# A change to a kernel

A Trainium2 kernel in Tile. Each change is traced through the code before it is run; then its result is given, and at the end why.

## The inputs

From the reference program:

~~~python
kernel_name = 'mk_sandwich_d1_jaxref_r8_140a74'
~~~

The reference program's inputs, by name, type and shape:

~~~text
L0_attn_x: float32 [2, 1024, 128]
L0_attn_wq: float32 [128, 1024]
L0_attn_wk_down: float32 [128, 64]
L0_attn_wv_down: float32 [128, 64]
L0_attn_wk_up: float32 [32, 128]
L0_attn_wv_up: float32 [32, 128]
L0_attn_wo: float32 [1024, 128]
L0_ffn_gate_weight: float32 [32, 128]
L0_ffn_gate_bias: float32 [32]
L0_ffn_w_gate: float32 [32, 128, 64]
L0_ffn_w_up: float32 [32, 128, 64]
L0_ffn_w_down: float32 [32, 64, 128]
L0_ffn_shared_w_gate: float32 [128, 64]
L0_ffn_shared_w_up: float32 [128, 64]
L0_ffn_shared_w_down: float32 [64, 128]
L0_ffn_anchor_w_gate: float32 [16, 128, 32]
L0_ffn_anchor_w_up: float32 [16, 128, 32]
L0_ffn_anchor_w_down: float32 [16, 32, 128]
~~~

## The kernel

This version passes the check below. Parts that the changes do not touch are left out, as marked.

~~~python
import itertools
from contextlib import ExitStack
import concourse.bass as bass
import concourse.tile as tile
from concourse import mybir
from concourse.bass import ts
from concourse.masks import make_identity
from concourse._compat import with_exitstack
F32 = mybir.dt.float32
BF16 = mybir.dt.bfloat16
AF = mybir.ActivationFunctionType
ALU = mybir.AluOpType
AX = mybir.AxisListType
PSUM = bass.MemoryType.PSUM
P = 128
EPS = 1e-5
BIG = 3.0e38
EXP_LN = "natural_log_exp_and_others"
HALF = 1.5e38
@with_exitstack
def attn_moe_block(
    ctx: ExitStack,
# ... lines 23 to 42 left out
):
    nc = tc.nc
    B, T, D = x.shape
    NT = T // P
    QC = 256
    TQ = QC // P
    NQ = T // QC
    BC = 512
    NB = T // BC
    TB = BC // P
    NH = wq.shape[1] // P
    L = wk_up.shape[0]
    G = wk_down.shape[1] // L
    R = NH // G
    scale = float(P) ** -0.5
    E, _, MI = w_gate.shape
    A, _, AI = anchor_w_gate.shape
    SI = shared_w_gate.shape[1]
    NG, TOPG, TOPK = 4, 2, 6
    EG = E // NG
    EC = P // MI
    AC = P // AI
    EH, AH = EG // EC, A // NG // AC
    NC = EH + AH
    GW = EG + A // NG
    assert AH == 1 and EG * MI == EH * P and GW * NG == E + A
    SL = 256
    JL = SL // P
    parts = [(b, t, TB) for b in range(B) for t in range(0, NT, TB)]
    NTS = TB * len(parts)
    NS = TOPG * NTS * P // SL + NG - 1
    full_after = [-(-(TOPG * n * TB * P - NG * (SL - 1)) // SL) for n in (2, 3)]
    ROW = D + E + A + NG
    const = ctx.enter_context(tc.tile_pool(name="const", bufs=1))
    work = ctx.enter_context(tc.tile_pool(name="work", bufs=2))
    small = ctx.enter_context(tc.tile_pool(name="small", bufs=2))
    psum = ctx.enter_context(tc.tile_pool(name="psum", bufs=1, space=PSUM))
    def bank(name, dtype=F32):
        return psum.tile([P, 2048 // mybir.dt.size(dtype)], dtype, tag="s", name=name, bufs=7)
    def acc(name):
        return psum.tile([P, 512], F32, tag="o", name=name, bufs=1)
    x_sb = [const.tile([P, NT, D], F32, name=f"x{b}") for b in range(B)]
    xr = [x[b].rearrange("(t p) d -> p t d", p=P) for b in range(B)]
    wq_sb = work.tile([P, NH, P], F32, tag="wide", name="wq_sb", bufs=3)
    wkup_sb = const.tile([L, P], F32, name="wkup_sb")
    wvup_sb = const.tile([L, P], F32, name="wvup_sb")
    wkd_sb = const.tile([P, G, L], F32, name="wkd_sb")
    wvd_sb = const.tile([P, G * L], F32, name="wvd_sb")
    wo_sb = const.tile([P, NH, D], F32, name="wo_sb")
    gw_sb = const.tile([E, D], F32, name="gw_sb")
    bias_sb = const.tile([P, E], F32, name="bias_sb")
    half = NT // 2
    nc.sync.dma_start(out=x_sb[0][:, 0:half, :], in_=xr[0][:, 0:half, :])
    nc.scalar.dma_start(out=wkup_sb, in_=wk_up)
# ... lines 97 to 101 left out
    nc.sync.dma_start(out=wkd_sb, in_=wk_down.rearrange("d (g l) -> d g l", l=L))
    nc.sync.dma_start(out=x_sb[0][:, half:NT, :], in_=xr[0][:, half:NT, :])
    nc.sync.dma_start(out=wvd_sb, in_=wv_down)
    nc.sync.dma_start(out=wvup_sb, in_=wv_up)
# ... lines 106 to 109 left out
    dram = ctx.enter_context(tc.tile_pool(name="dram", bufs=1, space=bass.MemoryType.DRAM))
    wgu = dram.tile([NG, P, 2, NC * P], F32, name="wgu")
# ... lines 112 to 119 left out
                in_=aw[ts(g, AC), :, :].rearrange("a h i -> h a i"),
            )
    wd_sb = const.tile([P, NG * NC, D], F32, name="wd_sb")
    for g in range(NG):
        nc.sync.dma_start(
            out=wd_sb[:, g * NC : g * NC + EH, :],
            in_=w_down[ts(g, EG), :, :].rearrange("(c e) i h -> (e i) c h", e=EC),
        )
        nc.sync.dma_start(
            out=wd_sb[:, g * NC + EH, :], in_=anchor_w_down[ts(g, AC), :, :].rearrange("a i h -> (a i) h")
        )
    sgu_sb = const.tile([P, 2 * SI], F32, name="sgu_sb")
    nc.sync.dma_start(out=sgu_sb[:, 0:SI], in_=shared_w_gate)
    nc.sync.dma_start(out=sgu_sb[:, SI : 2 * SI], in_=shared_w_up)
    swd_sb = const.tile([2 * SI, D], F32, name="swd_sb")
    nc.sync.dma_start(out=swd_sb[SI : 2 * SI, :], in_=shared_w_down)
    placed = dram.tile([NS * SL, ROW], F32, name="placed")
    results = dram.tile([NTS * P * TOPG + NS * SL, D], F32, name="results")
    cw_slots = [dram.tile([E + A, SL], F32, name=f"cw_slot{i}") for i in range(NS)]
    nc.scalar.preload_act_table_set(EXP_LN)
    ones = const.tile([P, P], BF16, name="ones")
    nc.gpsimd.memset(ones, 1.0)
    ident = const.tile([P, P], F32, name="ident")
    make_identity(nc, ident)
    minus_half = const.tile([P, 1], F32, name="minus_half")
    nc.gpsimd.memset(minus_half, -0.5)
    ident_bf = const.tile([P, P], BF16, name="ident_bf")
    nc.gpsimd.tensor_copy(ident_bf, ident)
    later = const.tile([P, P], BF16, name="later")
    nc.gpsimd.memset(later, 0.0)
    nc.gpsimd.affine_select(
        out=later, in_=later, compare_op=ALU.is_ge, fill=-BIG, base=0,
        pattern=[[-1, P]], channel_multiplier=1,
    )
    NU = G * NQ
    neg_parts = []
    for i in range(3):
        t = const.tile([P, TQ, R, L], BF16, name=f"parts{i}")
        nc.gpsimd.memset(t, 0.0)
        neg_parts.append(t)
    rep = const.tile([P, L], F32, name="rep")
    nc.gpsimd.tensor_tensor(rep, ident[:, 0:L], ident[:, L : 2 * L], ALU.add)
    for k in range(2, P // L):
        nc.gpsimd.tensor_tensor(rep, rep, ident[:, k * L : (k + 1) * L], ALU.add)
    ones32 = const.tile([P, L], F32, name="ones32")
    nc.gpsimd.memset(ones32, 1.0)
    before = const.tile([P, P], BF16, name="before")
    nc.gpsimd.memset(before, 1.0)
    nc.gpsimd.affine_select(
        out=before, in_=before, compare_op=ALU.is_ge, fill=0.0, base=-1,
        pattern=[[1, P]], channel_multiplier=-1,
    )
    number = const.tile([1, NS], F32, name="number")
    for i in range(NS):
        nc.gpsimd.memset(number[:, i : i + 1], float(i))
    zero = const.tile([P, D + E + A], F32, name="zero")
    nc.gpsimd.memset(zero, 0.0)
    spare_i, spare = (
        work.tile([P, JL * ROW], dtype, tag="got", name=name, bufs=3)[:, 0 : NS * JL * NG].rearrange(
            "p (k g) -> p k g", g=NG
        )
        for dtype, name in ((mybir.dt.int32, "spare_i"), (F32, "spare"))
    )
    nc.gpsimd.iota(
        spare_i, [[P, NS * JL], [0, NG]], base=NTS * P * TOPG, channel_multiplier=1
    )
    nc.gpsimd.tensor_copy(spare, spare_i)
    step_by = const.tile([1, len(parts), NG], F32, name="step_by")
    nc.gpsimd.memset(step_by, 1.0)
    nc.gpsimd.memset(step_by[:, :, 0:1], float(1 - NG))
    nc.gpsimd.memset(step_by[:, 0:1, 0:1], 0.0)
    step_by = step_by.rearrange("p k g -> p (k g)")
    by_place = placed.rearrange("(k p) c -> p k c", p=P)
    nc.sync.dma_start(
        out=by_place[:, :, 0 : D + E + A],
        in_=zero.unsqueeze(1).to_broadcast([P, NS * JL, D + E + A]),
    )
    nc.sync.dma_start(out=by_place[:, :, D + E + A : ROW], in_=spare)
    token_i = const.tile([P, NTS], mybir.dt.int32, name="token_i")
    nc.gpsimd.iota(token_i, [[TOPG * P, NTS]], base=0, channel_multiplier=TOPG)
    token_row = const.tile([P, NTS], F32, name="token_row")
    nc.gpsimd.tensor_copy(token_row, token_i)
    E_ = mybir.EngineType
    ctx.enter_context(tc.manual_schedule(engines={E_.PE, E_.DVE, E_.Activation, E_.Pool, E_.SP}))
    loaded = [EXP_LN]
    def tables(name):
        if name != loaded[0]:
            nc.scalar.preload_act_table_set(name)
            loaded[0] = name
    side, ends, moves = [], [], []
    wakes, now = {}, 0
    HOP = 2
    def tick():
        nonlocal now
        now += 1
        for queue in (ends, moves, side):
            for piece in list(queue):
                if wakes.get(piece, 0) > now:
                    continue
                gap = next(piece, queue)
                if gap is queue:
                    queue.remove(piece)
                elif gap != 0:
                    wakes[piece] = now + (gap or 1)
                    break
    upT = const.tile([P, 2 * L + E], F32, name="upT")
    wkupT, wvupT, gwT = upT[:, 0:L], upT[:, L : 2 * L], upT[:, 2 * L : 2 * L + E]
    aq = const.tile([P, G, R * L], F32, name="aq")
    ao = const.tile([P, G, D], F32, name="ao")
    wkr = const.tile([P, G, R, L], F32, name="wkr")
    def fold_queries():
        pt = bank("pt_up")
        nc.tensor.transpose(pt[:, 0:L], wkup_sb, ident[0:L, 0:L])
        nc.vector.tensor_copy(wkupT, pt[:, 0:L])
        wqT = work.tile([P, NH, P], F32, tag="wide", name="wqT", bufs=3)
        for g in range(G):
            heads = range(g * R, (g + 1) * R)
            pt = bank("pt_wq")
            for i, h in enumerate(heads):
                nc.tensor.transpose(pt[:, ts(i, P)], wq_sb[:, h, :], ident)
            nc.scalar.copy(wqT[:, g * R : (g + 1) * R, :].rearrange("p h d -> p (h d)"), pt)
            yield
        for g in range(G):
            pa = bank("pa")
            for i in range(R):
                nc.tensor.matmul(
                    pa[:, ts(i, L)], lhsT=wqT[:, g * R + i, :], rhs=wkupT, start=True, stop=True
                )
            nc.scalar.mul(aq[:, g, :], pa[:, 0 : R * L], scale)
            yield
    def awake(n):
        idle = bank("idle")
        for _ in range(n):
            nc.tensor.matmul(
                idle, lhsT=ones, rhs=ones.unsqueeze(1).to_broadcast([P, 4, P]),
                start=True, stop=True,
            )
    def fold_values():
        pt = bank("pt_up2")
        nc.tensor.transpose(pt[:, 0:L], wvup_sb, ident[0:L, 0:L])
        nc.tensor.transpose(pt[:, L : L + E], gw_sb, ident[0:E, 0:E])
        nc.scalar.copy(upT[:, L : 2 * L + E], pt[:, 0 : L + E])
        yield
        pa = bank("pao")
        for g in range(G):
            for r in range(R):
                nc.tensor.matmul(
                    pa[ts(r, L), ts(g, D)], lhsT=wvupT, rhs=wo_sb[:, g * R + r, :],
                    start=True, stop=True,
                )
        nc.scalar.copy(ao.rearrange("p g c -> p (g c)"), pa[:, 0 : G * D])
        yield
    class Norm:
        def __init__(self, n, name):
            self.n = n
            for k, shape in (("st", [P, n, 6]), ("mv", [P, n, 2]), ("v", [P, n]), ("r0", [P, n]), ("t", [P, n]),
                             ("rs", [P, n]), ("nb", [P, n])):
                setattr(self, k, small.tile(shape, F32, tag=f"{k}{n}", name=f"{k}_{name}", bufs=3))
            self.var = self.mv[:, :, 1]
        def stats(self, srcs, first=0):
            for i, s in enumerate(srcs, first):
                nc.vector.bn_stats(self.st[:, i, :], s)
            for i in range(first, first + len(srcs)):
                nc.vector.bn_aggr(self.mv[:, i, :], self.st[:, i, :])
        def root(self):
            eng, v, t, r0 = nc.gpsimd, self.v, self.t, self.r0
            eng.tensor_scalar(v, self.var, EPS, None, ALU.add)
            eng.tensor_tensor(r0, v, minus_half.to_broadcast([P, self.n]), ALU.pow)
            eng.tensor_tensor(t, r0, r0, ALU.mult)
            eng.tensor_tensor(t, t, v, ALU.mult)
            eng.tensor_scalar(t, t, -0.5, 1.5, ALU.mult, ALU.add)
            eng.tensor_tensor(self.rs, r0, t, ALU.mult)
            eng.tensor_tensor(t, self.mv[:, :, 0], self.rs, ALU.mult)
            eng.tensor_scalar(self.nb, t, -1.0, None, ALU.mult)
        def apply(self, dst, src, i):
            nc.vector.tensor_scalar(
                dst, src, self.mv[:, i, 0:1], self.rs[:, i : i + 1], ALU.subtract, ALU.mult
            )
        def apply_act(self, dst, src, i):
            nc.scalar.activation(
                dst, src, AF.Identity, bias=self.nb[:, i : i + 1], scale=self.rs[:, i : i + 1]
            )
    def transposed(src, dst, name):
        pt = bank(f"pt_{name}")
        for i in range(4):
            nc.tensor.transpose(pt[:, ts(i, P)], src[:, i, :], ident)
        nc.scalar.copy(dst, pt)
    qkv = []
    for b in range(B):
        qT = work.tile([P, G, T], F32, tag="qT", name=f"qT{b}", bufs=2)
        kT = work.tile([P, G, T], F32, tag="kT", name=f"kT{b}", bufs=2)
        v = work.tile([P, NT, G * L], F32, tag="v", name=f"v{b}", bufs=2)
        qkv.append((qT, kT, v))
    projected = {}
    def project(b, c):
        qT, kT, v = qkv[b]
        xn = work.tile([P, TB, D], F32, tag="xn", name=f"xn{b}{c}", bufs=4)
        tiles = range(c * TB, (c + 1) * TB)
        norm = Norm(TB, f"in{b}{c}")
        norm.stats([x_sb[b][:, t, :] for t in tiles])
        yield b * HOP or 1
        norm.root()
        yield b * HOP or 1
        for i, t in enumerate(tiles):
            (norm.apply_act if b else norm.apply)(xn[:, i, :], x_sb[b][:, t, :], i)
        yield b * HOP or 1
        xnT = work.tile([P, BC], F32, tag="xnT", name=f"xnT{b}{c}")
        transposed(xn, xnT, f"xn{b}{c}")
        yield b * HOP or 1
        for g in range(G):
            for w, dst in (
                (wkr[:, g, :, :].rearrange("p r l -> p (r l)"), kT), (aq[:, g, :], qT),
            ):
                pp = bank(f"pp{b}")
                nc.tensor.matmul(pp, lhsT=w, rhs=xnT, start=True, stop=True)
                nc.scalar.copy(dst[:, g, ts(c, BC)], pp)
            projected[b, c] = g
            yield
        pv = bank(f"pvl{b}")
        for i in range(TB):
            nc.tensor.matmul(
                pv[:, ts(i, G * L)], lhsT=xnT[:, ts(i, P)], rhs=wvd_sb, start=True, stop=True
            )
        nc.scalar.copy(
            v[:, c * TB : (c + 1) * TB, :].rearrange("p t c -> p (t c)"), pv[:, 0 : TB * G * L]
        )
        projected[b, c] = G
        yield
# ... lines 348 to 353 left out
    def segments(q):
        tiles = [(j, (q * TQ + j + 1) * P) for j in range(TQ)]
        found = [[(j, 0, min(n, BC))] for j, n in tiles]
        found += [[(j, BC, n)] for j, n in tiles if n > BC]
        found.sort(key=lambda part: part[0][1] - part[0][2])
        while len(found) > q + 1:
            found[-2:] = [found[-2] + found[-1]]
        assert all(sum(k1 - k0 for _, k0, k1 in part) <= BC for part in found)
        return found
    def maxima(u):
        b, g, q = u
        qT, kT, _ = qkv[b]
        nm = small.tile([P, 2, TQ, R], F32, tag="nm", name=f"nm{b}{g}{q}", bufs=4)
        for i, part in enumerate(segments(q)):
            banks = [bank(f"sm{b}{g}{q}{i}") for _ in range(R)]
            at = 0
            ends = []
            for j, k0, k1 in part:
                qt = q * TQ + j
                for r in range(R):
                    nc.tensor.matmul(
                        banks[r][:, at : at + k1 - k0], lhsT=qT[ts(r, L), g, ts(qt, P)],
                        rhs=kT[ts(r, L), g, k0:k1], start=(at == 0), stop=False,
                        skip_group_check=True,
                    )
                at += k1 - k0
                if k1 == (qt + 1) * P:
                    ends.append(at)
            for r in range(R):
                for end in ends:
                    nc.tensor.matmul(
                        banks[r][:, end - P : end], lhsT=ident_bf, rhs=later, start=False,
                        stop=True, skip_group_check=True,
                    )
            for r in range(R):
                at = 0
                for j, k0, k1 in part:
                    nc.vector.tensor_reduce(
                        nm[:, k0 // BC, j, r : r + 1], banks[r][:, at : at + k1 - k0], AX.X,
                        ALU.max, negate=True,
                    )
                    at += k1 - k0
            if i == q:
                if (q + 1) * QC > BC:
                    nc.vector.tensor_tensor(nm[:, 0, :, :], nm[:, 0, :, :], nm[:, 1, :, :], ALU.min)
                split(u, nm[:, 0, :, :])
            yield
    def split(u, m0):
        parts = neg_parts[units.index(u) % len(neg_parts)]
        for k in range(3):
            part = parts[:, :, :, k]
            nc.gpsimd.tensor_copy(part, m0)
            if k < 2:
                nc.gpsimd.tensor_tensor(m0, m0, part, ALU.subtract)
    def turn(u):
        b, g, q = u
        parts = neg_parts[units.index(u) % len(neg_parts)]
        pt = bank(f"pm{b}{g}{q}", BF16)
        for i, j in enumerate((*range(TQ), TQ - 1)):
            nc.tensor.transpose(
                pt[:, ts(i, P)], parts[:, j, :, :].rearrange("p r l -> p (r l)"), ident_bf
            )
        mT = work.tile([P, QC + P], BF16, tag="mT", name=f"mT{b}{g}{q}", bufs=6)
        nc.vector.tensor_copy(mT, pt[:, 0 : QC + P])
        negT[u] = mT
    def pieces(u, s):
        if s < u[2]:
            return [(2 * s, 0, 0, QC), (2 * s + 1, QC, 0, QC)]
        return [(2 * s, 0, 0, QC), (2 * s + 1, QC, P, P)]
    def numerators(u, s):
        b, g, q = u
        qT, kT, _ = qkv[b]
        banks = [bank(f"s{b}{g}{q}{s}") for _ in range(R)]
        for i, (kt, at, lo, n) in enumerate(pieces(u, s)):
            for r in range(R):
                rows = ts(r, L)
                nc.tensor.matmul(
                    banks[r][:, at : at + n], lhsT=kT[rows, g, ts(kt, P)],
                    rhs=qT[rows, g, q * QC + lo : q * QC + lo + n], start=(i == 0), stop=False,
                    skip_group_check=True,
                )
        mT = negT[u]
        m = at + n
        for r in range(R):
            rows = ts(r, L)
            if s < q:
                less = mT[rows, 0:QC].unsqueeze(1).to_broadcast([L, 2, QC])
                dst = banks[r].rearrange("p (i c) -> p i c", c=QC)
            else:
                less, dst = mT[rows, :], banks[r][:, 0:m]
            nc.tensor.matmul(
                dst, lhsT=ones[rows, :], rhs=less, start=False, stop=True, skip_group_check=True
            )
        tables(EXP_LN)
        pr = work.tile([P, R, 2 * QC], F32, tag="wide", name=f"pr{b}{g}{q}{s}", bufs=3)
        for r in range(R):
            nc.scalar.activation(pr[:, r, 0:m], banks[r][:, 0:m], AF.Exp)
        if s == q:
            own = pr.rearrange("p r (i c) -> p r i c", c=QC)[:, :, :, 0:P]
            nc.gpsimd.affine_select(
                out=own, in_=own, compare_op=ALU.is_ge, fill=0.0, base=0,
                pattern=[[0, R], [0, 2], [1, P]], channel_multiplier=-1,
            )
        return pr
    ot = {}
    def values(u, s, pr, o):
        b, g, _ = u
        for kt, at, lo, n in pieces(u, s):
            for r in range(R):
                nc.tensor.matmul(
                    o[ts(r, L), lo : lo + n], lhsT=qkv[b][2][:, kt, ts(g, L)],
                    rhs=pr[:, r, at : at + n],
                    start=(kt == 0), stop=False, skip_group_check=True,
                )
    def sums(u, s, pr, o):
        for kt, at, lo, n in pieces(u, s):
            for r in range(R):
                nc.tensor.matmul(
                    o[ts(r, L), QC + lo : QC + lo + n], lhsT=ones32,
                    rhs=pr[:, r, at : at + n], start=False, stop=True, skip_group_check=True,
                )
        b, g, q = u
        if s == q:
            t = work.tile([P, 2 * QC], F32, tag="raw", name=f"raw{b}{g}{q}", bufs=3)
            nc.scalar.copy(t, o)
            ends.append(normalized(u, t))
    def normalized(u, t):
        b, g, q = u
        own, total = t[:, 0:QC], t[:, QC : 2 * QC]
        r = work.tile([P, QC], F32, tag="rsum", name=f"rsum{b}{g}{q}", bufs=2)
        tables(EXP_LN)
        nc.scalar.activation(r, total, AF.Ln)
        nc.scalar.activation(r, r, AF.Exp, scale=-1.0)
        yield HOP
        ot[u] = work.tile([P, QC], F32, tag="ot", name=f"ot{b}{g}{q}", bufs=NU + 2)
        nc.gpsimd.tensor_tensor(total, total, r, ALU.mult)
        nc.gpsimd.tensor_scalar(total, total, -1.0, 2.0, ALU.mult, ALU.add)
        nc.gpsimd.tensor_tensor(own, own, r, ALU.mult)
        nc.gpsimd.tensor_tensor(ot[u], total, own, ALU.mult)
        yield
    def attention():
        items = [(u, gen) for u in units for gen in [maxima(u)] for _ in range(u[2] + 1)]
        through = {u: i + 1 for i, (u, _) in enumerate(items)}
        need = [through[units[0]]]
        for k in range(1, len(steps)):
            ahead = steps[min(k if k < 4 else k + 1, len(steps) - 1)][0]
            need.append(max(need[-1], through[ahead]))
        done = 0
        turned = 0
        finished = 0
        def one_item():
            nonlocal done, finished
            u, gen = items[done]
            while projected.get((u[0], u[2] * QC // BC), -1) < u[1]:
                tick()
            assert units.index(u) < turned + len(neg_parts)
            next(gen)
            done += 1
            finished += through[u] == done
        def turn_ready(upto):
            nonlocal turned
            while turned < upto:
                turn(units[turned])
                turned += 1
        o = {}
        waiting = None
        def weigh(entry):
            u, s, pr = entry
            while projected.get((u[0], u[2] * QC // BC), -1) < G:
                tick()
            if s == 0:
                o[u] = acc(f"o{u[0]}{u[1]}{u[2]}")
            values(u, s, pr, o[u])
        for k, (u, s) in enumerate(steps):
            while done < need[k]:
                one_item()
                if k == 0:
                    tick()
                    awake(3)
            ready = finished
            turn_ready(units.index(u) + 1)
            pr = numerators(u, s)
            if k > 5:
                tick()
            if waiting:
                weigh(waiting)
            turn_ready(ready)
            tick()
            if done < len(items):
                one_item()
            if k > 5:
                tick()
            if waiting:
                sums(*waiting, o[waiting[0]])
            waiting = (u, s, pr)
            tick()
            if any(need[j] - done > j - k - 1 for j in range(k + 1, len(steps))):
                one_item()
                tick()
        weigh(waiting)
        sums(*waiting, o[waiting[0]])
    chosen = const.tile([P, NTS, NG], F32, name="chosen")
    preceded = const.tile([P, NTS, NG], F32, name="preceded")
    routed = set()
    hTs = {}
    rows = {}
    for b in range(B):
        hTs[b] = const.tile([P, T], F32, name=f"hT{b}")
    def route(s):
        b, t0, n = parts[s]
        name = f"{b}{t0}"
        while any((b, g, q) not in ot for g in range(G) for q in range(t0 // TQ, (t0 + n) // TQ)):
            yield 0
        yield HOP
        x1 = x_sb[b][:, t0 : t0 + n, :]
        tiles = range(n)
        norm = Norm(n, f"attn{name}")
        an = work.tile([P, n, D], F32, tag="xn", name=f"an{name}", bufs=4)
        po = bank(f"po{name}")
        for t in tiles:
            for g in range(G):
                nc.tensor.matmul(
                    po[:, ts(t, P)],
                    lhsT=ot[b, g, (t0 + t) // TQ][:, ts((t0 + t) % TQ, P)], rhs=ao[:, g, :],
                    start=(g == 0), stop=(g == G - 1),
                )
        yield
        nc.scalar.copy(an.rearrange("p t d -> p (t d)"), po)
        yield HOP
        norm.stats([an[:, t, :] for t in tiles])
        yield HOP
        norm.root()
        yield HOP
        for t in tiles:
            norm.apply_act(an[:, t, :], an[:, t, :], t)
        for t in (0, 2):
            part = x1[:, t : t + 2, :]
            nc.gpsimd.tensor_tensor(part, part, an[:, t : t + 2, :], ALU.add)
        yield HOP + 1
        norm = Norm(n, f"moe{name}")
        norm.stats([x1[:, t, :] for t in tiles])
        yield HOP
        norm.root()
        yield HOP
        row = rows[s] = const.tile([P, n, ROW], F32, name=f"rows{name}")
        h, cw = row[:, :, 0:D], row[:, :, D : D + E + A]
        for t in tiles:
            norm.apply_act(h[:, t, :], x1[:, t, :], t)
        yield HOP
        hT = hTs[b][:, t0 * P : (t0 + n) * P]
        pt = bank(f"pt_h{name}")
        for t in tiles:
            nc.tensor.transpose(pt[:, ts(t, P)], h[:, t, :], ident)
        yield
        nc.scalar.copy(hT, pt)
        yield HOP
        pl = bank(f"pl{name}")
        for t in tiles:
            nc.tensor.matmul(pl[:, ts(t, E)], lhsT=hT[:, ts(t, P)], rhs=gwT, start=True, stop=True)
        yield
        def scratch(kind, shape):
            return small.tile([P, n, *shape], F32, tag=kind, name=f"{kind}{name}", bufs=2)
        score = scratch("score", [E])
        flat = score.rearrange("p t e -> p (t e)")
        in_attention = loaded[0] == EXP_LN
        if in_attention:
            nc.scalar.activation(flat, pl[:, 0 : n * E], AF.Exp, scale=-1.0)
        else:
            loaded[0] = None
            nc.scalar.activation(flat, pl[:, 0 : n * E], AF.Sigmoid)
        yield HOP
# ... lines 625 to 651 left out
        gm = scratch("gm", [NG])
        own = chosen[:, s * TB : s * TB + n, :]
        nc.vector.tensor_tensor(own, grep[:, :, 0:NG], gs[:, :, 0:NG], ALU.not_equal)
        nc.vector.tensor_scalar(gm, own, -0.5, 2.0 * HALF, ALU.add, ALU.mult)
        nc.vector.tensor_tensor(
            ms[:, :, 0:E].rearrange("p t (g e) -> p t g e", e=EG),
# ... lines 658 to 702 left out
        yield
        own = chosen[:, s * TB : s * TB + n, :]
        below = preceded[:, s * TB : s * TB + n, :]
        nc.gpsimd.memset(below[:, :, 0:1], 0.0)
        for g in range(1, NG):
            nc.gpsimd.tensor_tensor(
                below[:, :, g : g + 1], below[:, :, g - 1 : g], own[:, :, g - 1 : g], ALU.add
            )
        nc.gpsimd.tensor_tensor(
            row[:, :, D + E + A : ROW], below,
            token_row[:, s * TB : s * TB + n].unsqueeze(2).to_broadcast([P, n, NG]), ALU.add,
        )
        routed.add(("weights", s))
        yield
    place_of = const.tile([P, TOPG, NTS], mybir.dt.uint32, name="place_of")
    starts = const.tile([P, len(parts), NG], F32, name="starts")
    base = const.tile([P, NG], F32, name="base")
    taken = const.tile([P, NG], F32, name="taken")
    nslots = const.tile([P, 1], F32, name="nslots")
    between = small.tile([P, 1], F32, tag="between", name="between", bufs=1)
    NK = 24
    key = const.tile([1, NK], F32, name="key")
# ... lines 725 to 728 left out
    def tiny(name, shape, dtype=F32):
        return small.tile(shape, dtype, tag=name, name=name, bufs=1)
    def place(s):
        while ("weights", s) not in routed or s and ("places", s - 1) not in routed:
            yield 0
        own = chosen[:, s * TB : (s + 1) * TB, :]
        mb = tiny("mb", [P, TB, NG], BF16)
        nc.gpsimd.tensor_copy(mb, own)
        yield HOP
        pp = bank(f"rank{s}")
# ... lines 739 to 751 left out
        yield HOP
        rank, total = rank[:, 0:TB, :], rank[:, TB, :]
        eng = nc.gpsimd
        free, rest, more, new, near, far, up = (
            tiny(k, [P, NG]) for k in ("free", "rest", "more", "new", "near", "far", "up")
        )
        eng.tensor_scalar(free, taken, -1.0, float(SL), ALU.mult, ALU.add)
        eng.tensor_tensor(rest, total, free, ALU.subtract)
        eng.tensor_scalar(more, rest, 0.0, None, ALU.is_gt)
        eng.tensor_scalar(new, rest, float(SL), None, ALU.is_gt)
# ... lines 762 to 776 left out
        eng.tensor_tensor(pos, pos, rank, ALU.add)
        eng.tensor_tensor(pos, pos, own, ALU.mult)
        pos2 = tiny("pos2", [P, TB, NG])
        eng.tensor_tensor(pos2, pos, preceded[:, s * TB : (s + 1) * TB, :], ALU.mult)
        eng.tensor_tensor(pos, pos, pos2, ALU.subtract)
        for k, p in enumerate((pos, pos2)):
            eng.tensor_tensor(p[:, :, 0:2], p[:, :, 0:2], p[:, :, 2:4], ALU.add)
            eng.tensor_tensor(p[:, :, 0], p[:, :, 0], p[:, :, 1], ALU.add)
            eng.tensor_copy(place_of[:, k, s * TB : (s + 1) * TB], p[:, :, 0])
        moves.append(move_rows(s))
        eng.tensor_tensor(up, start, new, ALU.add)
        eng.tensor_copy(nslots, up[:, NG - 1 : NG])
# ... lines 789 to 791 left out
        eng.tensor_tensor(base, base, up, ALU.add)
        eng.tensor_tensor(taken, taken, total, ALU.add)
        eng.tensor_scalar(new, new, float(SL), None, ALU.mult)
        eng.tensor_tensor(taken, taken, new, ALU.subtract)
        routed.add(("places", s))
        yield HOP
        if s:
            yield from ordered(s)
    def move_rows(s):
        yield HOP
        for k in range(TOPG):
            for t in range(TB):
# ... lines 804 to 813 left out
                yield 2
        routed.add(("moved", s))
    order = const.tile([1, NK], F32, name="order")
    def ordered(s):
        flag, slot = tiny("flag", [1, NK]), tiny("slot", [1, NG])
# ... lines 819 to 864 left out
        groups = const.tile([1, NS], mybir.dt.int32, name=f"groups{s}")
        nc.vector.tensor_copy(groups, group)
        if s < 3:
            slots = const.tile([1, NS], mybir.dt.int32, name=f"slots{s}")
            nc.vector.tensor_copy(slots, order[:, 0:NS])
        yield HOP
        def load(t, lo, hi, most, engines):
            _, found = nc.values_load_multi_w_load_instructions(
                t[0:1, lo:hi], engines=engines, min_val=0, max_val=most,
                skip_runtime_bounds_check_because="the tables hold slots and groups alone",
            )
            return dict(zip(range(lo, hi), found))
        some.groups.update(load(groups, *known, NG - 1, (E_.PE, E_.SP, E_.Pool)))
        if s < 3:
            some.slots.update(load(slots, known[0], known[1] if s == 1 else NS, NS - 1, (E_.SP,)))
        routed.add(("order", s))
    def weights(name, src):
        wb = work.tile([P, 2, NC * P], F32, tag="wb", name=f"wb{name}")
        nc.sync.dma_start(out=wb, in_=src)
        return wb
    def spread_tile(name):
        return work.tile([P, NC * SL], F32, tag="spread", name=f"spread{name}", bufs=3)
    def quarter(name):
        return work.tile([P, QC], F32, tag="quarter", name=name, bufs=6)
    class Slots:
        groups, slots = {}, {}
        wbs, got, hTp, spreads, acc_of, to_row = {}, {}, {}, {}, {}, {}
        done = 0
        def begin(self):
            while ("order", 1) not in routed or ("moved", 1) not in routed:
                yield 0
            self.fetch_weights(0)
# ... lines 897 to 904 left out
            self.fetch_spread(1)
            routed.add("begun")
        def ready(self, i, what):
            if i >= full_after[0]:
                while (what, 2 if i < full_after[1] else 3) not in routed:
                    tick()
        def fetch_weights(self, i):
            if i < NS:
                self.ready(i, "order")
                self.wbs[i] = weights(
                    f"s{i}", wgu[bass.ds(self.groups[i], 1)].rearrange("o h k c -> h (o k) c")
                )
        def fetch_rows(self, i):
            if i < NS:
                self.ready(i, "moved")
                t = work.tile([P, JL * ROW], F32, tag="got", name=f"got{i}", bufs=3)
                self.got[i] = t.rearrange("p (j c) -> p j c", j=JL)
                nc.sync.dma_start(
                    out=self.got[i].unsqueeze(1),
                    in_=placed.rearrange("(s p j) c -> p s j c", p=P, j=JL)[
                        :, bass.ds(self.slots[i], 1), :, :
                    ],
                )
        def turn_rows(self, i):
# ... lines 929 to 943 left out
            self.to_row[i] = small.tile([P, JL], mybir.dt.uint32, tag="to_row", name=f"to_row{i}", bufs=4)
            nc.gpsimd.tensor_copy(
                self.to_row[i].unsqueeze(2), got[:, :, D + E + A : ROW][:, :, bass.ds(self.groups[i], 1)]
            )
        def fetch_spread(self, i):
            if i >= NS:
                return
            t = self.spreads[i] = spread_tile(f"s{i}").rearrange("p (c t) -> p c t", t=SL)
            own = cw_slots[i][bass.ds(self.groups[i] * GW, GW), :]
            for e in range(EC):
                nc.sync.dma_start(
                    out=t[ts(e, MI), 0:EH, :].rearrange("p c t -> p (c t)"),
                    in_=own[ts(e, EH), :].rearrange("c t -> (c t)").partition_broadcast(MI),
                )
            for a in range(AC):
                nc.sync.dma_start(
                    out=t[ts(a, AI), EH, :], in_=own[EG + a, :].partition_broadcast(AI)
                )
        def hidden(self, i, k):
            wb, hT, sp = self.wbs[i], self.hTp[i], self.spreads[i]
            hid = work.tile([P, 2 * SL], F32, tag="hid", name=f"hids{i}{k}", bufs=5)
            pair = range(2 * k, min(2 * k + 2, NC))
            if len(pair) == 2:
                pg, pu = (bank(f"p{n}s{i}{k}") for n in "gu")
                both = [(pg, 0, 0), (pu, 0, 1)]
            else:
                pg = pu = bank(f"pa{i}")
                both = [(pg, 0, 0), (pg, SL, 1)]
            for p, at, m in both:
                for c in pair:
                    lo = at + (c - pair[0]) * SL
                    nc.tensor.matmul(
                        p[:, lo : lo + SL], lhsT=wb[:, m, ts(c, P)], rhs=hT,
                        start=(lo == 0), stop=(c == pair[-1]), skip_group_check=True,
                    )
            n = len(pair) * SL
            up = pu[:, both[1][1] : both[1][1] + n]
            loaded[0] = None
            nc.scalar.activation(hid[:, 0:n], pg[:, 0:n], AF.Silu)
            nc.vector.tensor_tensor(hid[:, 0:n], hid[:, 0:n], up, ALU.mult)
            nc.vector.tensor_tensor(
                hid[:, 0:n], hid[:, 0:n],
                sp[:, pair[0] : pair[-1] + 1, :].rearrange("p c t -> p (c t)"), ALU.mult,
            )
            return hid
        def down(self, i, k, hid):
            if k == 0:
                self.acc_of[i] = acc(f"ys{i}")
            o = self.acc_of[i]
            for c in range(2 * k, min(2 * k + 2, NC)):
                w = wd_sb[:, bass.ds(self.groups[i] * NC + c, 1), :].rearrange("p o d -> p (o d)")
                for j in range(JL):
                    at = (c - 2 * k) * SL + j * P
                    nc.tensor.matmul(
                        o[:, ts(j, D)], lhsT=hid[:, at : at + P], rhs=w,
                        start=(c == 0 and j == 0), stop=(c == NC - 1), skip_group_check=True,
                    )
            if 2 * k + 2 >= NC:
                y = quarter(f"ys{i}")
                nc.scalar.copy(y, o[:, 0 : JL * D])
                for j in range(JL):
                    nc.gpsimd.memset(between, 0.0)
                    move = nc.gpsimd.indirect_dma_start(
                        out=results[:, :],
                        out_offset=bass.IndirectOffsetOnAxis(ap=self.to_row[i][:, j : j + 1], axis=0),
                        in_=y[:, ts(j, D)], in_offset=None,
                    )
                    tc.declare_no_dep(move.ins, group="results", reason="each row is one place's")
                    tc.add_to_no_dep_group("results", move.ins)
                self.done = i + 1
        def run(self):
            while "begun" not in routed:
                tick()
            ahead = []
            for i in range(NS):
                for k in range(-(-NC // 2)):
                    ahead.append((i, k, self.hidden(i, k)))
                    if len(ahead) > 2:
                        self.down(*ahead.pop(0))
                    if k == 0:
                        self.turn_rows(i + 2)
                        self.fetch_weights(i + 1)
                    if k == 2:
                        self.fetch_spread(i + 2)
                        self.fetch_rows(i + 3)
                    for _ in range(3):
                        tick()
            for entry in ahead:
                self.down(*entry)
    def finish(s):
        b, t0, n = parts[s]
        while ("weights", s) not in routed:
            yield 0
        yield 3
        ps = bank(f"psh{s}")
        nc.tensor.matmul(
            ps, lhsT=sgu_sb, rhs=hTs[b][:, t0 * P : (t0 + n) * P], start=True, stop=True
        )
        yield
        sh = work.tile([P, BC], F32, tag="sh", name=f"sh{s}", bufs=1)
        loaded[0] = None
        nc.scalar.activation(sh[SI : 2 * SI, :], ps[0:SI, :], AF.Silu)
        yield HOP
        nc.vector.tensor_tensor(sh[SI : 2 * SI, :], sh[SI : 2 * SI, :], ps[SI : 2 * SI, :], ALU.mult)
        yield HOP
        py = bank(f"py{s}")
        for t in range(n):
            nc.tensor.matmul(
                py[:, ts(t, D)], lhsT=sh[SI : 2 * SI, ts(t, P)], rhs=swd_sb[SI : 2 * SI, :],
                start=True, stop=True,
            )
        yield
        own = shares[s] = work.tile([P, n, D], F32, tag="xn", name=f"shared{s}", bufs=4)
        nc.scalar.copy(own.rearrange("p t d -> p (t d)"), py)
        yield
        while some.done < (min(NS, TOPG * 3 * TB * P // SL + NG - 1) if s < 3 else NS):
            yield 0
        last = s == len(parts) - 1
        yield 0 if last else 8
        both = work.tile([P, R, 2 * QC], F32, tag="wide", name=f"y{s}", bufs=3)
        both = both.rearrange("p r c -> p (r c)")[:, 0 : n * TOPG * D]
        nc.sync.dma_start(
            out=both.rearrange("p (t c) -> p t c", t=n),
            in_=results[0 : NTS * P * TOPG, :].rearrange("(t p k) d -> p t (k d)", p=P, k=TOPG)[
                :, s * TB : s * TB + n, :
            ],
        )
        yield 4
        both = both.rearrange("p (t k d) -> p t k d", t=n, k=TOPG)
        y = both[:, :, 0, :]
        eng = nc.vector if last else nc.gpsimd
        eng.tensor_tensor(y, y, both[:, :, 1, :], ALU.add)
        eng.tensor_tensor(own, y, own, ALU.add)
        yield HOP
        norm = Norm(n, f"out{s}")
        norm.stats([own[:, t, :] for t in range(n)])
        yield HOP
        norm.root()
        yield HOP
        for t in range(n):
            norm.apply_act(own[:, t, :], own[:, t, :], t)
        yield HOP
        eng.tensor_tensor(own, own, x_sb[b][:, t0 : t0 + n, :], ALU.add)
        nc.sync.dma_start(
            out=out[b, t0 * P : (t0 + n) * P, :].rearrange("(t p) d -> p t d", p=P), in_=own
        )
        yield
    shares = {}
    first, second = project(0, 0), project(0, 1)
    fold = fold_queries()
    nc.gpsimd.tensor_copy(wkr, wkd_sb.unsqueeze(2).to_broadcast([P, G, R, L]))
    awake(7)
    for piece in (
        first, first, fold, None, fold, first, second, None, second, fold, first, fold, second,
        first, second,
    ):
        if piece is None:
            awake(3)
        else:
            next(piece)
    side += [first, second, fold_values(), project(1, 0), project(1, 1)]
    some = Slots()
    for s in range(len(parts)):
        side += [route(s), place(s)]
        if s == 1:
            side.append(some.begin())
    attention()
    side += [finish(s) for s in range(len(parts))]
    some.run()
    while side or ends or moves:
        tick()
_INS = [
    "L0_attn_x", "L0_attn_wq", "L0_attn_wk_down", "L0_attn_wv_down", "L0_attn_wk_up",
    "L0_attn_wv_up", "L0_attn_wo", "L0_ffn_gate_weight", "L0_ffn_gate_bias", "L0_ffn_w_gate",
    "L0_ffn_w_up", "L0_ffn_w_down", "L0_ffn_shared_w_gate", "L0_ffn_shared_w_up",
    "L0_ffn_shared_w_down", "L0_ffn_anchor_w_gate", "L0_ffn_anchor_w_up", "L0_ffn_anchor_w_down",
]
_OUTS = [((2, 1024, 128), "float32")]
def kernel(**inputs):
    import numpy as _np
    import concourse.bacc as _bacc
    import concourse.tile as _tile
    from concourse import mybir as _mybir
    from concourse.bass_utils import run_bass_kernel_spmd as _run
    nc = _bacc.Bacc("TRN2", target_bir_lowering=False, num_devices=1)
    arrays, args = {}, []
    for name in _INS:
        a = _np.ascontiguousarray(inputs[name])
        arrays[f"in_{name}_dram"] = a
        args.append(nc.dram_tensor(f"in_{name}_dram", a.shape, _mybir.dt.from_np(a.dtype), kind="ExternalInput").ap())
    for i, (shape, dtype) in enumerate(_OUTS):
        dt = _mybir.dt.from_np(_np.dtype(dtype))
        args.append(nc.dram_tensor(f"out_{i}_dram", shape, dt, kind="ExternalOutput").ap())
    with _tile.TileContext(nc) as tc:
        attn_moe_block(tc, *args)
    r = _run(nc, [arrays], core_ids=[0])
    got = tuple(r.results[0][f"out_{i}_dram"] for i in range(len(_OUTS)))
    return got[0]
~~~

## The check

Each version is built for the chip and then run in the instruction-level simulator with its race detector on. The run must end, and the outputs must be finite and agree with the reference within bounds. A version can fail by a data race, a semaphore race, a deadlock, NaN or inf, wrong values, a read of memory that it has not written, or a refusal by the build. The simulator fills memory that was never written with NaN and refuses most reads of bytes that still belong to an earlier tile. Tile gives a tile its slot at its first write; tiles of one tag take their slots in the order in which the code first writes them, while other ready work may be reordered; a deadlock over slots is found when the kernel is built.

## Change 1, to the kernel above

~~~diff
--- before.py
+++ after.py
@@ -208,11 +208,12 @@
             loaded[0] = name
     side, ends, moves = [], [], []
     wakes, now = {}, 0
+    at_once = [1]
     HOP = 2
     def tick():
         nonlocal now
         now += 1
-        for queue in (ends, moves, side):
+        for queue, most in ((ends, 1), (moves, 1), (side, at_once[0])):
             for piece in list(queue):
                 if wakes.get(piece, 0) > now:
                     continue
@@ -221,7 +222,9 @@
                     queue.remove(piece)
                 elif gap != 0:
                     wakes[piece] = now + (gap or 1)
-                    break
+                    most -= 1
+                    if not most:
+                        break
     upT = const.tile([P, 2 * L + E], F32, name="upT")
     wkupT, wvupT, gwT = upT[:, 0:L], upT[:, L : 2 * L], upT[:, 2 * L : 2 * L + E]
     aq = const.tile([P, G, R * L], F32, name="aq")
@@ -486,10 +489,9 @@
         nc.scalar.activation(r, r, AF.Exp, scale=-1.0)
         yield HOP
         ot[u] = work.tile([P, QC], F32, tag="ot", name=f"ot{b}{g}{q}", bufs=NU + 2)
-        nc.gpsimd.tensor_tensor(total, total, r, ALU.mult)
-        nc.gpsimd.tensor_scalar(total, total, -1.0, 2.0, ALU.mult, ALU.add)
-        nc.gpsimd.tensor_tensor(own, own, r, ALU.mult)
-        nc.gpsimd.tensor_tensor(ot[u], total, own, ALU.mult)
+        nc.vector.scalar_tensor_tensor(total, total, -1.0, r, ALU.mult, ALU.mult)
+        nc.vector.tensor_tensor(own, own, r, ALU.mult)
+        nc.vector.scalar_tensor_tensor(ot[u], total, 2.0, own, ALU.add, ALU.mult)
         yield
     def attention():
         items = [(u, gen) for u in units for gen in [maxima(u)] for _ in range(u[2] + 1)]
@@ -530,6 +532,8 @@
                 if k == 0:
                     tick()
                     awake(3)
+            if k == NT:
+                at_once[0] = 2
             ready = finished
             turn_ready(units.index(u) + 1)
             pr = numerators(u, s)
~~~

### Trace

1. The diff in order.
   - Hunk 1: new Python list `at_once = [1]`. `tick` pairs each queue with a limit: `ends` 1, `moves` 1, `side` `at_once[0]`.
   - Hunk 2: `break` happens only after `most` pieces have yielded non-zero.
   - Hunk 3: in `normalized`, four Pool instructions become three DVE instructions on `raw` (`own`, `total`), `rsum` and `ot`.
   - Hunk 4: at `k == NT`, `at_once[0] = 2`, and it is never reset. No tile, tag or bufs number changes.

2. Arithmetic of hunk 3. Old: `total = 2 - total*r`, `own = own*r`, `ot = total*own`. New: `total = (total*-1)*r`, `own = own*r`, `ot = (total+2)*own`. These are the same value. `total` and `own` are halves of `t`, [128, 256] F32, in SBUF. All operands start at partition 0, so the two SBUF inputs share a quadrant, which the Trainium skill asks for on VectorE. In-place use is element by element, with no shifted overlap. The operands are legal.

3. Producers for hunk 3. `t` is written by `nc.scalar.copy(t, o)` and `r` by the two activations. Both are emitted before the `yield HOP`, hence before the DVE reads. `ot[u]` gets its first write from the last DVE instruction, and route's matmuls read it after `(b, g, q) not in ot` turns false. That key is set in the same generator resumption that emits the three instructions, so no reader is traced in between. The neighbours on DVE depend on tiles that Tile tracks. This hunk closes.

4. Meaning of the limit. NT = 1024/128 = 8, so from step 8 two `side` pieces may advance in one tick. The loop copies the queue with `list(queue)`, so removal is safe, and a piece that yields 0 costs nothing. `most` is rebound for each queue. The Python itself is sound.

5. What order means here. `tc.manual_schedule(engines={PE, DVE, Activation, Pool, SP})` covers every compute engine, so the emitted order matters for each queue. The Trainium skill's PSUM page states that the ScalarE and VectorE queues are strict FIFO. An instruction waiting for a slot therefore holds everything behind it on its engine. The question is which tags with few slots are now first-written before their previous tile's last reader is emitted.

6. Banks, tag "s", 7 slots. A route holds `po` across one `yield`. Two pieces might take two banks, and `turn` (1) plus `numerators` (4) make 7 before the next tick. That count fits, though a project piece can add two more. Parts of the producers (`ordered`, `place`) are left out, so this count cannot be finished. It stays open and is not needed for what follows.

7. Tag "sh", `bufs=1`, in `finish`. Its life: `nc.scalar.activation(sh[SI : 2 * SI, :], ps[0:SI, :], AF.Silu)` first-writes it on ACT; `yield HOP` (2 ticks); a DVE multiply; `yield HOP`; then PE matmuls into `py` read it as `lhsT`. So the slot is released four ticks after its first write at the earliest. Does a second `finish` reach its Silu before then?

8. The old limit of 1, with nothing ahead in the queue and tick 1 the first:
   - `finish(0)` yields 3 at t1, `finish(1)` at t2, `finish(2)` at t3.
   - f0: psh at t4, Silu at t5, wakes at t7.
   - f1: psh at t6.
   - f0: multiply at t7.
   - f1: Silu at t8.
   - f0: py at t9.

   f1's Silu precedes f0's py, but f0's DVE multiply is already emitted. ACT waits for PE, PE's py waits for a multiply that is ahead in DVE, and nothing loops back. f2's psh comes only at t12, after f1's multiply at t11; f1's py is at t13 and f2's Silu later. The old schedule spaces the slot.

9. The new limit of 2, same conditions:
   - t1: f0 and f1 yield 3. t2: f2 (and f3, if its route is done).
   - t4: f0 psh, f1 psh.
   - t5: f0 Silu, then f1 Silu.
   - t6: f2 and f3 psh.
   - t7: f0 multiply, f1 multiply.
   - t8: f2 Silu, f3 Silu.
   - t9: f0 py, f1 py.

   f1's Silu on ACT at t5 must wait for f0's py at t9, and f0's DVE multiply is emitted only at t7. Thus ACT stands still from f1's Silu until DVE reaches f0's multiply and PE reaches f0's py.

10. What comes between? `some.run()` emits one `hidden` and then `for _ in range(3): tick()`. A `hidden` emits an ACT Silu into `hid`, then `nc.vector.tensor_tensor(hid[:, 0:n], hid[:, 0:n], up, ALU.mult)` on DVE. If one falls between t5 and t7, the cycle is:
    - ACT: f1's Silu waits for the slot, released by f0's py.
    - PE: f0's py waits for f0's DVE multiply.
    - DVE: f0's multiply stands behind the `hid` multiply.
    - The `hid` multiply waits for the `hid` Silu, which stands behind f1's Silu on ACT.

    Nothing can move.

11. Can the phase miss it? Two of every three gaps between ticks hold no `hidden`, so t5 to t7 alone misses it in one phase of three. The next pair tests it again. f2 and f3 emit Silu at t8. At t9 and t10 both places go to f0 and f1 (py, then the copy to `own`), and f2's multiply comes at t11. Three gaps, t8 to t11, always contain one `hidden`. f3's Silu at t8 waits for f2's py, whose multiply is behind that `hidden`'s DVE multiply: the same cycle. If f3 is late because `route(3)` is unfinished, this second pair is spaced differently.

12. Correction to the idealised ticks. At the end of `attention` some route and place pieces may still sit ahead in `side`, and the deciding lines of `ordered`, `place` and `begin` are partly left out. They can delay f0 and f1, but earlier entries only take places. Taking one place, they reduce the rest to the old rhythm for that tick; idle ticks bring the pair back. During those ticks a route's own ACT work followed by dependent DVE work, such as `apply_act` or the score activation, can stand in for `hidden`. If "begun" is still missing, the first ticks of `run` carry no `hidden`, which is the main escape.

13. Other places. `xn` (4 slots) and `wide` (3) in `finish` are also taken by pairs. `wide`'s `y{s}` is read some ticks after its load, and three slots cover two tails. `score` and its like have two slots for routes running in pairs. The shared tiles of `place` are chained by `("places", s - 1)`, though the overlap with `ordered` is partly unseen.

14. Weighing. The DVE rewrite is sound in value, operands and order. The doubled service of `side` lets two `finish` pieces write `sh` in one tick although the tag has one slot and its first reader is two ticks later. With FIFO ACT and DVE and interleaved `hidden` work, that closes a cycle over a slot, found at build. It ranks above any bank-count doubt, and no printed line orders f1's Silu after f0's multiply. The forecast is a deadlock, with some room for a phase that avoids it.

Verdict before the run: it deadlocks (chance of passing: 14 in 100).

### Result

The version deadlocked.

~~~text
DeadlockException: Deadlock detected!
Tile sh1_4036 (needed by I-4037, InstActivation from kernel.py::1049) is waiting for a slot of tag 'sh' of pool 'work' (bufs=1); all of that tag's slots are held by sh0_4033.
If the tiles on a line above must be live at the same time, raise bufs= for their tag or give some of them another tag.
  line 1141, in kernel: with _tile.TileContext(nc) as tc:
~~~

## Trying a fix

Steps 9 and 10 found it. The message's `sh1_4036` is `finish(1)`'s `sh`, which activation I-4037, its Silu, needs, while `sh0_4033` of `finish(0)` holds the one slot of tag `sh`. A repair can emit `finish(0)`'s `py` matmuls before that Silu.

~~~diff
--- before.py
+++ after.py
@@ -1040,4 +1040,6 @@
             yield 0
         yield 3
+        while s and ("shared", s - 1) not in routed:
+            yield 0
         ps = bank(f"psh{s}")
         nc.tensor.matmul(
@@ -1057,4 +1059,5 @@
                 start=True, stop=True,
             )
+        routed.add(("shared", s))
         yield
         own = shares[s] = work.tile([P, n, D], F32, tag="xn", name=f"shared{s}", bufs=4)
~~~

Each later `finish` now emits its Silu only after the previous one's multiply and `py` matmuls, so the slot's release is never behind the waiting ACT instruction. The gate chains forwards from `finish(0)` and takes no memory. The pair limit of 2 and the DVE rewrite stay. The remaining risk is a second slot cycle, in banks of tag `s` or the tails' `wide` and norm tiles, which this deadlock may have hidden; three slots there should suffice. Chance of passing: 72 in 100.

The patched version passed the check.

The run confirms that the patch cures the fault for the check; the patched version was not run on a chip. The limit of 2 and the DVE rewrite stay, though no run tested either alone. Two `finish` pieces can no longer overlap from `psh` to `py`, and even the `psh` matmul waits, which the `sh` slot did not need. Nothing printed shows another place that must be mended. The forecast's doubts about tags `s` and `wide` did not come true.

## Why change 1 failed

A tile's first write waits until its tag has a free slot. While it waits it must not hold up, in its own queue or through a chain of other queues, the last reader of the tile that gives up the slot, or anything that this reader needs. It comes from `bufs=1` on `sh` together with `manual_schedule`, where a waiting instruction holds all behind it on its engine. The middle link through `hidden` is likely; the message does not name it. Before the change, one side piece per tick put f1's Silu after f0's multiply.

On a chip. The build stops while the instructions are being ordered, so no program exists and nothing reaches a chip.

The trace in hindsight. Steps 7 to 10 decided it and hold. The tile and instruction ids in the message lie close together, which fits the same-tick pair of step 9.

Step 12 rested on left-out lines of `ordered`, `place` and `begin`; the escape that it allowed for did not save the build. The bank count of step 6 and the pairs of step 13 stayed open until the fix was run. The patched version keeps the limit of 2 and those tags, so they do not stop the build there.

To carry over. When a change lets several generator pieces advance in one tick under a manual order, check each tag whose tiles those pieces write. A first write that reuses a slot closes no cycle over that slot when it is emitted after the last reader of the tile that gives the slot up. Emitted earlier, as in step 8, it passes only if neither that reader nor anything it waits for can be held up behind the write.
